# A change to a kernel

A Trainium2 kernel in raw Bass. Each change is traced through the code before it is run; then its result is given, and at the end why.

## The inputs

The reference program's inputs, by name, type and shape:

~~~text
x: float32 [16, 128, 1024]
ctx_4096: float32 [16, 128, 1024]
mask_SxS2_bk0: bool [128, 128]
L0_xattn_w_q: float32 [1024, 1024]
L0_xattn_w_k: float32 [256, 1024]
L0_xattn_w_v: float32 [256, 1024]
L0_xattn_w_out: float32 [1024, 1024]
L0_ffn_w12: float32 [2048, 1024]
L0_ffn_b12: float32 [2048]
L0_ffn_w3: float32 [1024, 1024]
L0_ffn_b3: float32 [1024]
~~~

## The kernel

This version passes the check below. Parts that the changes do not touch are left out, as marked.

~~~python
from contextlib import ExitStack
import concourse.bass as bass
from concourse import mybir
F32 = mybir.dt.float32
F16 = mybir.dt.float16
BF16 = mybir.dt.bfloat16
U32 = mybir.dt.uint32
U8 = mybir.dt.uint8
ALU = mybir.AluOpType
ACT = mybir.ActivationFunctionType
AX_X = mybir.AxisListType.X
RMAX = bass.bass_isa.ReduceOp.max
P = 128
D = 1024
KC = D // P
SEQ = 128
HEADS, GROUPS, DH = 32, 8, 32
HPG = HEADS // GROUPS
KV = GROUPS * DH
TOK = 16 * SEQ
U = 2
AB = U * SEQ
NB = TOK // AB
FB = 512
NF = TOK // FB
FT = FB // P
M = D
MC = M // P
HALF = 512
EPS = 1e-5
VW = DH + 2
EXPONENT = 0x7F800000
MASKED = -(2.0 ** 100)
XN_SCALE = 2.0 ** 8
W_SCALE = 2.0 ** 13
Q_FACTOR = 2.0 ** -13 * DH ** -0.5
KV_FACTOR = 2.0 ** -20
C_SCORE = 2.0 ** -14
C_OUT = 2.0 ** -19
C_HID = 2.0 ** -21
C_FFN = 2.0 ** -26
NDMA_STACK = 12
def xattn_ffn(nc, x, ctx_t, mask, wq_t, wk_t, wv_t, wo_t, w12_t, b12_t, w3_t, b3_row, out):
    x_blocks = x.rearrange("(b u p) d -> b p u d", b=NB, p=P)
    x1_dram = nc.dram_tensor("x1_scratch", (TOK, D), F32, kind="Internal").ap()
# ... lines 46 to 48 left out
    def at(blocks, i):
        return blocks[bass.ds(i, 1)].rearrange("o p u d -> (o p) u d")
    with ExitStack() as stack:
        def sb(name, shape, dt):
            return stack.enter_context(nc.sbuf_tensor(name, shape, dt))
        def sem(name):
            return stack.enter_context(nc.semaphore(name))
# ... lines 56 to 59 left out
        def carve(arena, at_, n, dt=F16):
            w = n * (2 if dt is F32 else 1)
            v = arena[:, at_:at_ + w]
            return (v.bitcast(dt) if dt is F32 else v), at_ + w
# ... lines 64 to 96 left out
        score = sb("score", [P, 4, U, HPG * SEQ], F32)
# ... lines 98 to 104 left out
        yn = yn.rearrange("p (s c n) -> p s c n", s=2, c=KC)
        hid, o = carve(arena_work, o, 2 * MC * FB)
        hid = hid.rearrange("p (s c n) -> p s c n", s=2, c=MC)
        y_res, o = carve(arena_work, o, FT * D, F32)
        y_res = y_res.rearrange("p (u d) -> p u d", u=FT)
        assert o <= arena_work.shape[1], o
        silu = prob_t[:, :, :, :, :].rearrange("p a b c d -> p (a b c d)")[:, 0:2 * 2 * FB].bitcast(F32) \
            .rearrange("p (r n) -> p r n", r=2)
        gated = score[:, 0, :, :]
        b3_all = score[:, 2, :, :].rearrange("p u n -> p (u n)")
        ident = sb("ident", [P, P], F32)
        mask_u8 = sb("mask_u8", [P, SEQ], U8)
        mask_add = sb("mask_add", [P, SEQ], F32)
        b12 = sb("b12", [P, 2 * MC], F32)
        b2_scaled = sb("b2_scaled", [P, MC], F32)
        NW = 5 + 2 + 4 + MC + 4
        NSCALE = NW - (MC - 1)
        CH_K, CH_V, CH_O = 3, 6, 7
        CH_12, CH_3 = CH_O + 4, CH_O + 4 + MC
        w_max = sb("w_max", [P, NSCALE], F32)
        w_top = sb("w_top", [P, NSCALE], F32)
        w_exp = sb("w_exp", [P, NSCALE], F32)
        w_inv = sb("w_inv", [P, NSCALE], F32)
        w_scale = sb("w_scale", [P, NSCALE], F32)
        ctx_max = sb("ctx_max", [P, 1], F32)
# ... lines 130 to 145 left out
        row_max = sb("row_max", [P, 4, U * HPG], F32)
        neg_max = sb("neg_max", [P, 4, U * HPG], F32)
# ... lines 148 to 156 left out
        bank = [stack.enter_context(nc.psum_tensor(f"bank{i}", [P, HALF], F32)) for i in range(8)]
        B_SCORE, B_TURN, B_AV, B_ATTN_T, B_DENSE = bank[0:2], bank[2:4], bank[4], bank[5], bank[6:8]
        B_FFN = bank[4:8]
        B_XT = bank[0:4]
        s_mask, s_b12, s_b3 = sem("mask_loaded"), sem("b12_loaded"), sem("b3_loaded")
        s_wload = [sem(f"weights_loaded_{i}") for i in range(8)]
        s_wload += [sem(f"weights_loaded_{i}") if i in (11, 14, 15) else None for i in range(8, 16)]
        s_wlook, s_w12max, s_w12init = sem("w12_looked_at"), sem("w12_max_step"), sem("w12_max_init")
        s_wmax, s_wtop, s_wscale = sem("w_max_done"), sem("w_top_done"), sem("w_scale_done")
        s_wrow, s_wone, s_ctxrow, s_ctxone = sem("w_max_turned"), sem("w_one_done"), sem("ctx_turned"), sem("ctx_one_done")
        s_whi, s_wready = sem("w_hi_done"), sem("w_ready")
        s_wscaled, s_wpool = sem("w_scaled_on_pool"), sem("w_ready_on_pool")
        s_ident, s_vinit, s_ones = sem("ident_done"), sem("v_init_done"), sem("ones_done")
        s_xfirst = sem("first_row_tile_loaded")
        s_xload, s_ctxload, s_xres = sem("x_loaded"), sem("ctx_loaded"), sem("x_res_loaded")
        s_ctxmax, s_ctxtop, s_ctxscale = sem("ctx_max_done"), sem("ctx_top_done"), sem("ctx_scale_done")
        s_ctxhi, s_ctx = sem("ctx_hi_done"), sem("ctx_ready")
        s_norm, s_stat, s_var, s_rstd = sem("norm_done"), sem("stats_done"), sem("var_done"), sem("rstd_done")
        s_xt, s_xthi, s_xn = sem("x_turned"), sem("xn_hi_done"), sem("xn_ready")
        s_dense, s_dhi, s_dread = sem("dense_done"), sem("dense_hi_done"), sem("dense_read")
        s_qst = [sem("q_stack_loaded_0"), sem("q_stack_loaded_1")]
        s_kst = sem("k_stack_loaded")
        s_score, s_sread, s_neg, s_prob = sem("score_done"), sem("score_read"), sem("neg_max_done"), sem("prob_done")
        s_pt, s_pthi, s_ptread = sem("prob_turned"), sem("prob_t_hi_done"), sem("prob_t_ready")
        s_av, s_inv, s_avread = sem("av_done"), sem("inv_sum_done"), sem("attn_ready")
# ... lines 182 to 193 left out
        def dense0(t):
            return 0 if isinstance(t, int) and t == 0 else 16 * t - 4
        STEPS = GROUPS + 4
        CTX_SCALE_AT = 2
        ROWS_AT, ROWS_AT_END = GROUPS, 6
        FIRST = (0, 1, 2, 3, 6, 7, 8, 9, 4, 5, 10, 11)
        def ch_q(m):
            return (0, 1, 2, 2, 4, 4, 5, 5)[m]
        def parts(n):
            return 2 if n in (2, 4, 5) else 1
        def parts_before(n):
            return sum(parts(k) for k in range(n))
        def place(t, unit):
            return FIRST[unit] if isinstance(t, int) and t == 0 else unit
        def alone(engine):
            engine.sem_inc(s_alone, 1)
        chunks = []
        def q_pair(m, slot):
            chunks.append((ch_q(m), wq_t[m:m + 2].rearrange("k p n -> p k n"), slot, 2,
                           wq[:, 0, m:m + 2].rearrange("p m c o -> p (m c) o"),
                           wq[:, 1, m:m + 2].rearrange("p m c o -> p (m c) o")))
# ... lines 215 to 237 left out
        def stage(n):
            _, _, slot, width, _, _ = chunks[n]
            if slot >= 8:
                return arena_in[:, 4096 * (slot - 8):4096 * (slot - 7)].bitcast(F32)
            if slot >= 4:
                flat = score[:, :, :, :].rearrange("p m u n -> p (m u n)")
                return flat[:, (slot - 4) * 1024:(slot - 4 + width) * 1024]
            return wstage[:, slot * 1024:(slot + width) * 1024]
        def scale_of(n):
            return n if n <= CH_12 else CH_12 if n < CH_3 else n - (MC - 1)
        def col(n):
            return slice(scale_of(n), scale_of(n) + 1)
        W_OUT_SUM_AT = {0: CH_O, 1: CH_O + 1, 5: CH_O + 2, 6: CH_O + 3}
        W_OUT_TOP_AT = {2: CH_O, 3: CH_O + 1, 6: CH_O + 2, 7: CH_O + 3}
        W_OUT_AT = {3: CH_O, 4: CH_O + 1, 7: CH_O + 2, 8: CH_O + 3}
        TOP_ORDER = (0, 1, "ctx", 2, 3, 4, 5, 6)
        def top_bank(n):
            return (B_AV, B_ATTN_T)[TOP_ORDER.index(n) % 2] if n in TOP_ORDER else B_ATTN_T
# ... lines 256 to 258 left out
        def ready(n, part=None):
            if n in W12_ON_POOL:
                return s_wpool, W12_ON_POOL.index(n) + 1
            whole = sum(parts(k) for k in range(n) if k not in W12_ON_POOL)
            return s_wready, whole + (parts(n) if part is None else part + 1)
        def half_of(n, part):
            _, _, _, width, hi, lo = chunks[n]
            src = stage(n)
            if parts(n) == 1:
                return src.rearrange("p (c o) -> p c o", c=KC), hi, lo
            src = src.rearrange("p (c o) -> p c o", c=2 * KC)[:, KC * part:KC * part + KC]
            return src, hi[:, KC * part:KC * part + KC], lo[:, KC * part:KC * part + KC]
        def split_in(t):
            if isinstance(t, int) and t == 1:
                return W_OUT_AT
            if isinstance(t, int) and t == NB - 1:
                return W12_AT
            if isinstance(t, int) and t == NB:
                return W12_AT_END
            return {}
        def rows_dst(t):
            if isinstance(t, int) and t >= NB:
                return yn[:, :, :, AB * (t - NB):AB * (t - NB) + AB]
            return xn
        @block.sync
        def _(sp):
            def load_chunk(n):
                for last in sorted(set(w_arrival[n][0])):
                    sp.wait_ge(*ready(last))
                if n == CH_12 + 2:
                    sp.wait_ge(s_dense, dense0(NB - 1) + GROUPS)
                if n in (CH_12 + 5, CH_12 + 6):
                    sp.wait_ge(s_dense, dense0(NB - 1) + GROUPS + 4)
                dst = stage(n) if parts(n) == 1 else stage(n).rearrange("p (k n) -> p k n", k=2)
                sp.dma_start(dst, chunks[n][1]).then_inc(s_wload[chunks[n][2]], 16)
            def load_ctx(t):
                sp.wait_ge(s_ctx, 4 * t)
                alone(sp)
                sp.dma_start(ctx_in[:, :], ctx_t[bass.ds(t, 1)].rearrange("o p n -> (o p) n")).then_inc(s_ctxload, 16)
            def stack_q(t, half):
                sp.wait_ge(s_dread, dense0(t) + place(t, 4 * half + 3) + 1)
                for j in range(HPG):
                    for r, part in ((0, 0), (1, 1), (2, 0)):
                        sp.dma_start(q_stack[DH * r:DH * r + DH, 4 * half:4 * half + 4, j, :],
                                     q_part[DH * j:DH * j + DH, half, part]).then_inc(s_qst[half], 16)
            def stack_k(t):
                sp.wait_ge(s_dread, dense0(t) + place(t, GROUPS + 1) + 1)
                for g in range(4):
                    for r, part in ((0, 0), (1, 0), (2, 1)):
                        sp.dma_start(k_stack[DH * r:DH * r + DH, :, g, :],
                                     k_part[DH * g:DH * g + DH, part]).then_inc(s_kst, 16)
            def load_x(t):
                sp.wait_ge(s_xt, 4 * t)
                alone(sp)
                rows = at(x1_blocks, t - NB) if isinstance(t, int) and t >= NB else at(x_blocks, t)
                sp.dma_start(x_in, rows).then_inc(s_xload, 16)
            def store_x1(t):
                sp.wait_ge(s_dread, dense0(t + 1) if not (isinstance(t, int) and t == NB) else dense0(t) + 4)
                alone(sp)
                sp.dma_start(at(x1_blocks, t - 1), x_res).then_inc(s_x1, 16)
                if not (isinstance(t, int) and t == NB):
                    sp.wait_ge(s_x1, 16 * t)
                    alone(sp)
                    sp.dma_start(x_res, at(x_blocks, t)).then_inc(s_xres, 16)
            def iteration(t, early=(), late=(), tail=()):
                load_x(t + 1)
                for n in early:
                    load_chunk(n)
                for half in range(2):
                    sp.wait_ge(s_score, 16 * (t - 1) + 8 * half + 8)
                    alone(sp)
                    stack_q(t, half)
                    if half == 0 and not (isinstance(t, int) and t == NB - 1):
                        load_ctx(t + 1)
                for n in late:
                    load_chunk(n)
                sp.wait_ge(s_score, 16 * t)
                alone(sp)
                stack_k(t)
                for n in tail:
                    load_chunk(n)
# ... lines 340 to 346 left out
            load_x(1)
            sp.dma_start(mask_u8[:, :], mask).then_inc(s_mask, 16)
            stack_q(0, 0)
            load_ctx(1)
# ... lines 351 to 393 left out
            load_chunk(CH_3 + 1)
            sp.wait_ge(s_pt, 16 * NB)
            sp.dma_start(b3_all, b3_row.broadcast_to([P, D])).then_inc(s_b3, 16)
            sp.wait_ge(s_dense, dense0(NB) + 4)
            sp.dma_start(y_res, at(x1_ffn, 0)).then_inc(s_yres, 16)
# ... lines 399 to 403 left out
        def _(pool):
            def top(n):
                pool.wait_ge(s_wmax, scale_of(n) + 1)
                pool.partition_all_reduce(w_top[:, col(n)], w_max[:, col(n)], P, RMAX).then_inc(s_wtop, 1)
            def chunk_lo(n):
                _, _, _, _, hi, lo = chunks[n]
                i = W12_ON_POOL.index(n)
                src = stage(n)
                pool.wait_ge(s_whi, parts_before(n) + 1)
                pool.tensor_tensor(src, src, w_scale[:, col(n)].broadcast_to([P, src.shape[1]]), ALU.mult)\
                    .then_inc(s_wscaled, 1)
                pool.wait_ge(s_wscaled, i + 1)
                pool.tensor_tensor(lo, src.rearrange("p (c o) -> p c o", c=KC), hi, ALU.subtract)\
                    .then_inc(s_wpool, 1)
            def root(n, r):
                pool.wait_ge(s_var, n + 1)
                pool.tensor_tensor(rstd[:, r:r + 1], var_scaled[:, r:r + 1], minus_half[:, :], ALU.pow)\
                    .then_inc(s_rstd, 1)
            def split_ctx(t, k):
# ... lines 423 to 425 left out
                if k == 0:
                    pool.wait_ge(s_ctxscale, t + 1)
                    if not (isinstance(t, int) and t == 0):
                        pool.wait_ge(s_dense, dense0(t))
                pool.tensor_tensor(hi, ctx_in[:, cols], spread, ALU.mult).then_inc(s_ctxhi, 1)
                pool.wait_ge(s_ctxhi, 8 * t + 2 * k + 1)
                pool.tensor_tensor(ctx_in[:, cols], ctx_in[:, cols], spread, ALU.mult).then_inc(s_ctxhi, 1)
                pool.wait_ge(s_ctxhi, 8 * t + 2 * k + 2)
                pool.tensor_tensor(lo, ctx_in[:, cols], hi, ALU.subtract).then_inc(s_ctx, 1)
            def iteration(t, tops=(), los=(), los_after=()):
                if not (isinstance(t, int) and t == NB):
                    for k in range(4):
                        split_ctx(t, k)
                for n in tops:
                    top(n)
                for n in los:
                    chunk_lo(n)
                for u in range(U):
                    root(2 * t + 2 + u, u)
                for n in los_after:
                    chunk_lo(n)
            pool.memset(ident[:, :], 0.0).then_inc(s_ident, 1)
            pool.wait_ge(s_ident, 1)
            pool.affine_select(out=ident[:, :], in_=ident[:, :], compare_op=ALU.not_equal, fill=1.0, base=0,
# ... lines 450 to 470 left out
            def ffn_block(f, prefetch):
                for u in range(FT):
                    if isinstance(f, int) and f == 0:
                        top(CH_3 + u)
                    if prefetch:
                        root(2 * NB + FT * (f + 1) + u, u % 2)
                pool.wait_ge(s_yres, 16 * f + 16)
                for u in range(FT):
                    ins = pool.tensor_tensor(y_res[:, u], y_res[:, u], b3_all, ALU.add)
                ins.then_inc(s_yresb, 1)
            ffn_block(0, True)
            with pool.Fori(1, NF - 1) as f:
# ... lines 483 to 485 left out
        def _(act):
            w12_free = {CH_12: GROUPS, CH_12 + 4: GROUPS + 1, CH_12 + 5: GROUPS + 2, CH_12 + 6: GROUPS + 4}
            def high(n, part=0):
                slot = chunks[n][2]
                src, hi, _ = half_of(n, part)
                act.wait_ge(s_wload[slot], w_arrival[n][1])
                act.wait_ge(s_wscale, scale_of(n) + 1)
                if n in (CH_12 + 3, CH_12 + 6, CH_12 + 7):
                    act.wait_ge(*ready(n - 1))
                if n in w12_free:
                    act.wait_ge(s_dense, dense0(NB - 1) + w12_free[n])
                if n == CH_3:
                    act.wait_ge(s_dense, dense0(NB) + 4)
                act.activation(hi, src, ACT.Copy, scale=w_scale[:, col(n)]).then_inc(s_whi, 1)
            def chunk_sum(n):
                _, _, slot, _, hi, _ = chunks[n]
                act.wait_ge(s_wload[slot], w_arrival[n][1])
                act.activation(hi.bitcast(BF16), stage(n).rearrange("p (c o) -> p c o", c=KC * parts(n)), ACT.Abs,
                               accum_out=w_max[:, col(n)]).then_inc(s_wmax, 1)
            def turned_hi(t):
                for q in range(4):
                    u, h = q // 2, q % 2
                    act.wait_ge(s_xt, 4 * t + q + 1)
                    if q == 0 and isinstance(t, int) and t == NB:
                        for r in range(2):
                            act.wait_ge(s_qst[r], 16 * NDMA_STACK * NB)
                    if q == 0 and not (isinstance(t, int) and t in (0, NB + 1)):
                        act.wait_ge(s_dense, dense0(t - 1) + place(t - 1, GROUPS - 1) + 1)
                    act.activation(rows_dst(t)[:, 0, 4 * h:4 * h + 4, P * u:P * u + P],
                                   B_XT[q][:, :].rearrange("p (c n) -> p c n", c=4), ACT.Copy).then_inc(s_xthi, 1)
            def q_hi(t, m):
                if m % 4 == 0 and not (isinstance(t, int) and t == 0):
                    act.wait_ge(s_qst[m // 4], 16 * NDMA_STACK * t)
                act.wait_ge(s_dense, dense0(t) + place(t, m) + 1)
                act.activation(q_part[:, m // 4, 0, m % 4], B_DENSE[m % 2][:, 0:AB], ACT.Copy,
                               scale=Q_FACTOR).then_inc(s_dhi, 1)
            def k_hi(t, b):
                if b == 0 and not (isinstance(t, int) and t == 0):
                    act.wait_ge(s_kst, 16 * NDMA_STACK * t)
                act.wait_ge(s_dense, dense0(t) + place(t, GROUPS + b) + 1)
                act.activation(k_part[:, 0, b], B_DENSE[b][:, 0:AB], ACT.Copy, scale=KV_FACTOR).then_inc(s_dhi, 1)
            def v_hi(t, u, attend):
                if u == 0 and attend:
                    act.wait_ge(s_av, 8 * t)
                act.wait_ge(s_dense, dense0(t) + place(t, GROUPS + 2 + u) + 1)
                act.activation(v_aug[:, 0, u, :, 0:DH], B_DENSE[u][:, 0:KV].rearrange("p (g w) -> p g w", g=GROUPS),
                               ACT.Copy, scale=KV_FACTOR).then_inc(s_dhi, 1)
            def exps(a, m, u):
                act.wait_ge(s_neg, 8 * a + m + 1)
                for j in range(HPG):
                    s = score[:, m % 4, u, SEQ * j:SEQ * j + SEQ]
                    ins = act.activation(s, s, ACT.Exp, bias=neg_max[:, m % 4, HPG * u + j:HPG * u + j + 1],
                                         scale=c_score[:, m:m + 1])
                ins.then_inc(s_prob, 1)
            def prob_hi(a, m):
                for u in range(U):
                    if u == 0 and m >= 2:
                        act.wait_ge(s_av, 8 * a + m - 1)
                    act.wait_ge(s_pt, 16 * a + 2 * m + u + 1)
                    act.activation(prob_t[:, m % 2, 0, u], B_TURN[u][:, :], ACT.Copy).then_inc(s_pthi, 1)
            def attn_hi(t, m):
                a = t - 1
                act.wait_ge(s_ot, 8 * a + m + 1)
                if m == 0:
                    act.wait_ge(s_dense, dense0(t))
                act.activation(attn_t[:, 0, m], B_ATTN_T[:, 0:AB], ACT.Copy).then_inc(s_othi, 1)
            def iteration(t, project, attend):
                a = t - 1
                split = split_in(t)
                for s in range(STEPS):
                    if attend and 1 <= s <= GROUPS:
                        exps(a, s - 1, 0)
                    if attend and 2 <= s < GROUPS + 2:
                        prob_hi(a, s - 2)
                    if s in split:
                        high(split[s])
                    if attend and 4 <= s:
                        attn_hi(t, s - 4)
                    if project and 1 <= s <= GROUPS:
                        q_hi(t, s - 1)
                    if attend and 1 <= s <= GROUPS:
                        exps(a, s - 1, 1)
                    if project and s in (GROUPS + 1, GROUPS + 2):
                        k_hi(t, s - GROUPS - 1)
                    if isinstance(t, int) and t == 1 and s in W_OUT_SUM_AT:
                        chunk_sum(W_OUT_SUM_AT[s])
                if project:
                    v_hi(t, 0, attend)
                    v_hi(t, 1, attend)
                turned_hi(t + 1)
                if STEPS in split:
                    high(split[STEPS])
            chunk_sum(0)
            chunk_sum(1)
# ... lines 580 to 614 left out
            def y_hi(f):
                for q in range(8):
                    act.wait_ge(s_yt, 8 * (f - 1) + q + 1)
                    if q == 0:
                        act.wait_ge(s_h, 16 * f)
                    act.activation(yn[:, 0, 4 * (q % 2):4 * (q % 2) + 4, P * (q // 2):P * (q // 2) + P],
                                   B_XT[q % 4][:, :].rearrange("p (c n) -> p c n", c=4), ACT.Copy).then_inc(s_ythi, 1)
# ... lines 622 to 642 left out
        def _(pe):
            def turn_top(n):
                pe.wait_ge(s_wmax, n + 1)
                if n in TOP_ORDER:
                    k = TOP_ORDER.index(n)
                    if k >= 2 and TOP_ORDER[k - 2] == "ctx":
                        pe.wait_ge(s_ctxscale, 1)
                    elif k >= 2:
                        pe.wait_ge(s_wscale, TOP_ORDER[k - 2] + 1)
                else:
                    pe.wait_ge(s_wscale, n)
                pe.transpose(top_bank(n)[0:1, 0:P], w_max[:, col(n)], ident[:, :]).then_inc(s_wrow, 1)
            def spread_top(n):
                pe.wait_ge(s_wone, n + 1)
                pe.matmul(top_bank(n)[:, 0:1], ones[:, :], w_one[:, n:n + 1], start=True, stop=True).then_inc(s_wtop, 1)
            def turn_ctx_top(t):
                pe.wait_ge(s_ctxmax, t + 1)
                if isinstance(t, int) and t == 0:
                    pe.wait_ge(s_wscale, 2)
                dst = top_bank("ctx") if isinstance(t, int) and t == 0 else B_AV
                pe.transpose(dst[0:1, 0:P], ctx_max[:, :], ident[:, :]).then_inc(s_ctxrow, 1)
            def spread_ctx_top(t):
                pe.wait_ge(s_ctxone, t + 1)
                dst = top_bank("ctx") if isinstance(t, int) and t == 0 else B_AV
                pe.matmul(dst[:, 0:1], ones[:, :], ctx_one[:, :], start=True, stop=True).then_inc(s_ctxtop, 1)
            def product(dst, lhs, rhs, before=None):
                for c in range(KC):
                    if before:
                        before(c)
                    for n, (a, b) in enumerate(((0, 0), (0, 1), (1, 0))):
                        ins = pe.matmul(dst, lhs(a, c), rhs(b, c), start=(c == 0 and n == 0),
                                        stop=(c == KC - 1 and n == 2))
                return ins
            def dense(t, k, dst, lhs, rhs, before=None):
                if not (isinstance(t, int) and t == 0 and k < 2):
                    pe.wait_ge(s_dread, dense0(t) + k - 1)
                product(dst, lhs, rhs, before).then_inc(s_dense, 1)
            def q_proj(t, m, before=None):
                if isinstance(t, int) and t == 0:
                    pe.wait_ge(*ready(ch_q(m), m % 2 if parts(ch_q(m)) == 2 else None))
                if m == 0:
                    pe.wait_ge(s_xn, 4 * t + 4)
                dense(t, place(t, m), B_DENSE[m % 2][:, 0:AB], lambda s, c: wq[:, s, m, c], lambda s, c: xn[:, s, c],
                      before)
            def k_proj(t, b, before=None):
                if b == 0:
                    pe.wait_ge(s_ctx, 4 * t + 4)
                    if isinstance(t, int) and t == 0:
                        pe.wait_ge(*ready(CH_K))
                dense(t, place(t, GROUPS + b), B_DENSE[b][:, 0:AB], lambda s, c: wk[:, s, c, P * b:P * b + P],
                      lambda s, c: ctx[:, s, c], before)
            def v_proj(t, u):
                if isinstance(t, int) and t == 0:
                    pe.wait_ge(*ready(CH_V))
                dense(t, place(t, GROUPS + 2 + u), B_DENSE[u][:, 0:KV], lambda s, c: ctx[:, s, c, P * u:P * u + P],
                      lambda s, c: wv[:, s, c])
            def scores(t, m):
                a = t - 1
                if m == 0:
                    pe.wait_ge(s_kst, 16 * NDMA_STACK * t)
                    pe.wait_ge(s_xn, 4 * t + 4)
                if m % 4 == 0:
                    pe.wait_ge(s_qst[m // 4], 16 * NDMA_STACK * t)
                for u in range(U):
                    if m >= 1:
                        pe.wait_ge(s_sread, 16 * a + 2 * m + u - 1)
                    for j in range(HPG):
                        ins = pe.matmul(B_SCORE[u][:, SEQ * j:SEQ * j + SEQ],
                                        q_stack[0:3 * DH, m, j, SEQ * u:SEQ * u + SEQ],
                                        k_stack[0:3 * DH, m // 4, m % 4, SEQ * u:SEQ * u + SEQ],
                                        start=True, stop=True)
                    ins.then_inc(s_score, 1)
            def turn_prob(a, m):
                for u in range(U):
                    pe.wait_ge(s_prob, 16 * a + 2 * m + u + 1)
                    if m >= 1:
                        pe.wait_ge(s_ptread, 16 * a + 2 * m + u - 1)
                    for j in range(HPG):
                        ins = pe.transpose(B_TURN[u][:, SEQ * j:SEQ * j + SEQ],
                                           score[:, m % 4, u, SEQ * j:SEQ * j + SEQ], ident[:, :])
                    ins.then_inc(s_pt, 1)
            def weigh(t, m):
                a = t - 1
# ... lines 726 to 730 left out
                for u in range(U):
                    for j in range(HPG):
                        dst = B_AV[:, VW * (HPG * u + j):VW * (HPG * u + j) + VW]
                        for n, (p, v) in enumerate(((0, 0), (0, 1), (1, 0))):
                            ins = pe.matmul(dst, prob_t[:, m % 2, p, u, SEQ * j:SEQ * j + SEQ], v_aug[:, v, u, m],
                                            start=(n == 0), stop=(n == 2))
                ins.then_inc(s_av, 1)
            def turn_attn(a, m, with_top=None):
                pe.wait_ge(s_avread, 8 * a + m + 1)
                if m >= 1:
                    pe.wait_ge(s_otread, 8 * a + m)
                if with_top is not None:
                    pe.wait_ge(s_wscale, with_top + 1)
                for u in range(U):
                    ins = pe.transpose(B_ATTN_T[:, P * u:P * u + P], attn[:, m % 2, P * u:P * u + P], ident[:, :])
                ins.then_inc(s_ot, 1)
            def turn_x(t, attend):
                for q in range(4):
                    u, h = q // 2, q % 2
                    if q == 2 and isinstance(t, int) and t == 0:
                        turn_top(0)
                    if h == 0:
                        pe.wait_ge(s_norm, 2 * t + u + 1)
                    if attend and q == 0:
                        pe.wait_ge(s_sread, 16 * (t - 1))
                    if attend and q == 2:
                        pe.wait_ge(s_ptread, 16 * (t - 1))
                    for c in range(4):
                        ins = pe.transpose(B_XT[q][:, P * c:P * c + P],
                                           x_in[:, u, P * (4 * h + c):P * (4 * h + c) + P], ident[:, :])
                    ins.then_inc(s_xt, 1)
            def out_proj(t, q, k):
                a = t - 1
                h, u = q // 2, q % 2
                if q == 0:
                    pe.wait_ge(s_otread, 8 * a + 8)
                if isinstance(t, int) and t == 1 and u == 0:
                    pe.wait_ge(*ready(CH_O + 2 * h + 1))
                dense(t, k, B_DENSE[q % 2][:, :], lambda s, c: attn_t[:, s, c, P * u:P * u + P],
                      lambda s, c: wo[:, h, s, c])
            def iteration(t, project, attend):
                a = t - 1
                for s in range(STEPS):
                    if not project and s < 4:
                        out_proj(t - 1, s, 12 + s)
                    if attend and s < GROUPS:
                        scores(t, s)
                    if isinstance(t, int) and t == 1 and s in W_OUT_TOP_AT:
                        if s >= 5:
                            pe.wait_ge(s_otread, s - 4)
                        turn_top(W_OUT_TOP_AT[s])
                    if project and s == CTX_SCALE_AT - 1:
                        turn_ctx_top(t)
                    if project and s == CTX_SCALE_AT:
                        spread_ctx_top(t)
                    if attend and 2 <= s < GROUPS + 2:
                        turn_prob(a, s - 2)
                    if attend and 3 <= s < GROUPS + 3:
                        weigh(t, s - 3)
                    if isinstance(t, int) and t == 1 and s in W_OUT_TOP_AT:
                        spread_top(W_OUT_TOP_AT[s])
                    if attend and 4 <= s:
                        turn_attn(a, s - 4, W_OUT_TOP_AT.get(s) if isinstance(t, int) and t == 1 else None)
                    if project:
                        if s < GROUPS:
                            q_proj(t, s)
                        elif s < GROUPS + 2:
                            k_proj(t, s - GROUPS)
                        else:
                            v_proj(t, s - GROUPS - 2)
                turn_x(t + 1, attend)
                if not (isinstance(t, int) and t == NB - 1):
                    for q in range(4):
                        out_proj(t, q, 12 + q if project else q)
# ... lines 805 to 811 left out
            def top_in(n):
                def before(c):
                    if c == 3:
                        turn_top(n)
                    if c == 6:
                        spread_top(n)
                return before
# ... lines 819 to 823 left out
            spread_top(2)
            q_proj(0, 2, top_in(CH_K))
            q_proj(0, 3)
            k_proj(0, 0, top_in(4))
            k_proj(0, 1)
            q_proj(0, 4, top_in(5))
            q_proj(0, 5)
            q_proj(0, 6, top_in(CH_V))
            q_proj(0, 7)
            turn_x(1, False)
            for u in range(U):
                v_proj(0, u)
            iteration(1, True, True)
            with pe.Fori(2, NB - 1) as t:
                iteration(t, True, True)
            iteration(NB - 1, True, True)
            iteration(NB, False, True)
            def turn_y(f, half):
                for q in range(4 * half, 4 * half + 4):
                    u, h = q // 2, q % 2
                    if h == 0:
                        pe.wait_ge(s_norm, 2 * NB + FT * f + u + 1)
                    if q >= 4:
                        pe.wait_ge(s_yn, 8 * (f - 1) + q - 3)
                    for c in range(4):
                        ins = pe.transpose(B_XT[q % 4][:, P * c:P * c + P],
                                           y_in[:, u, P * (4 * h + c):P * (4 * h + c) + P], ident[:, :])
                    ins.then_inc(s_yt, 1)
            def ffn_block(f, prefetch):
                start = isinstance(f, int) and f == 0
# ... lines 854 to 883 left out
                    def last_hidden(c):
                        if q == 0 and c == KC - 1:
                            pe.wait_ge(s_hid, 8 * f + MC)
# ... lines 887 to 895 left out
        def _(dve):
            links = [0]
            def link(ins):
                ins.then_inc(s_chain, 1)
                links[0] += 1
                dve.wait_ge(s_chain, links[0])
            def chunk_max(n):
                slot = chunks[n][2]
                dve.wait_ge(s_wload[slot], w_arrival[n][1])
                dve.tensor_reduce(w_max[:, col(n)], stage(n), AX_X, ALU.max, apply_absolute_value=True)\
                   .then_inc(s_wmax, 1)
            def chunk_scale(n):
                c = col(n)
                if n < CH_12:
                    dve.wait_ge(s_wrow, n + 1)
                    dve.tensor_reduce(w_one[:, n:n + 1], top_bank(n)[0:1, 0:P], AX_X, ALU.max).then_inc(s_wone, 1)
                dve.wait_ge(s_wtop, scale_of(n) + 1)
                link(dve.tensor_scalar(w_top[:, c], top_bank(n)[:, 0:1] if n < CH_12 else w_top[:, c], 2.0 ** -100,
                                       None, ALU.max))
                link(dve.tensor_scalar(w_exp[:, c].bitcast(U32), w_top[:, c].bitcast(U32), EXPONENT, None,
                                       ALU.bitwise_and))
                link(dve.reciprocal(w_inv[:, c], w_exp[:, c]))
                dve.tensor_scalar(w_scale[:, c], w_inv[:, c], W_SCALE, None, ALU.mult).then_inc(s_wscale, 1)
            def chunk_lo(n, part=0):
                src, hi, lo = half_of(n, part)
                dve.wait_ge(s_whi, parts_before(n) + part + 1)
                dve.scalar_tensor_tensor(out=lo, in0=src, scalar=w_scale[:, col(n)], in1=hi,
                                         op0=ALU.mult, op1=ALU.subtract).then_inc(s_wready, 1)
            def row_stats(row_tile, n, r):
                for h in range(2):
                    ins = dve.bn_stats(stats[:, h, :], row_tile[:, HALF * h:HALF * h + HALF])
                ins.then_inc(s_stat, 1)
                dve.wait_ge(s_stat, 2 * n + 1)
                alone(dve)
                dve.bn_aggr(moments[:, r], stats[:, :, :].rearrange("p a b -> p (a b)")).then_inc(s_stat, 1)
                dve.wait_ge(s_stat, 2 * n + 2)
                dve.tensor_scalar(var_scaled[:, r:r + 1], moments[:, r, 1:2], EPS,
                                  XN_SCALE ** -2, ALU.add, ALU.mult).then_inc(s_var, 1)
            def normalise(row_tile, n, r):
                dve.wait_ge(s_rstd, n + 1)
                dve.tensor_scalar(row_tile, row_tile, moments[:, r, 0:1], rstd[:, r:r + 1],
                                  ALU.subtract, ALU.mult).then_inc(s_norm, 1)
            def turned_lo(t):
                for q in range(4):
                    u, h = q // 2, q % 2
                    dve.wait_ge(s_xthi, 4 * t + q + 1)
                    dst = (slice(None), slice(4 * h, 4 * h + 4), slice(P * u, P * u + P))
                    dve.tensor_tensor(rows_dst(t)[:, 1][dst], B_XT[q][:, :].rearrange("p (c n) -> p c n", c=4),
                                      rows_dst(t)[:, 0][dst], ALU.subtract).then_inc(s_xn, 1)
            def low(dst, src, factor, hi, n_hi):
                dve.wait_ge(s_dhi, n_hi)
                dve.scalar_tensor_tensor(out=dst, in0=src, scalar=factor, in1=hi, op0=ALU.mult, op1=ALU.subtract)\
                   .then_inc(s_dread, 1)
            def q_lo(t, m):
                low(q_part[:, m // 4, 1, m % 4], B_DENSE[m % 2][:, 0:AB], Q_FACTOR,
                    q_part[:, m // 4, 0, m % 4], 12 * t + place(t, m) + 1)
            def k_lo(t, b):
                low(k_part[:, 1, b], B_DENSE[b][:, 0:AB], KV_FACTOR, k_part[:, 0, b], 12 * t + place(t, GROUPS + b) + 1)
            def v_lo(t, u):
                low(v_aug[:, 1, u, :, 0:DH], B_DENSE[u][:, 0:KV].rearrange("p (g w) -> p g w", g=GROUPS), KV_FACTOR,
                    v_aug[:, 0, u, :, 0:DH], 12 * t + place(t, GROUPS + 2 + u) + 1)
            def row_maxima(a, m):
                for u in range(U):
                    if u == 0 and m >= 4:
                        dve.wait_ge(s_pt, 16 * a + 2 * m - 6)
                    dve.wait_ge(s_score, 16 * a + 2 * m + u + 1)
                    alone(dve)
                    for j in range(HPG):
                        ins = dve.tensor_tensor_reduce(
                            score[:, m % 4, u, SEQ * j:SEQ * j + SEQ], B_SCORE[u][:, SEQ * j:SEQ * j + SEQ],
                            mask_add[:, :], 1.0, MASKED * 2, ALU.add, ALU.max,
                            row_max[:, m % 4, HPG * u + j:HPG * u + j + 1])
                    ins.then_inc(s_sread, 1)
                dve.wait_ge(s_sread, 16 * a + 2 * m + 2)
                dve.tensor_scalar(neg_max[:, m % 4, :], row_max[:, m % 4, :], c_neg[:, m:m + 1], None, ALU.mult)\
                   .then_inc(s_neg, 1)
            def prob_lo(a, m):
                for u in range(U):
                    dve.wait_ge(s_pthi, 16 * a + 2 * m + u + 1)
                    dve.tensor_tensor(prob_t[:, m % 2, 1, u], B_TURN[u][:, :], prob_t[:, m % 2, 0, u], ALU.subtract)\
                       .then_inc(s_ptread, 1)
            def divide(a, m):
                av = B_AV[:, 0:VW * U * HPG].rearrange("p (h w) -> p h w", w=VW)
                dve.wait_ge(s_av, 8 * a + m + 1)
                dve.reciprocal(inv_sum[:, :].rearrange("p (h o) -> p h o", o=1), av[:, :, DH:DH + 1])\
                   .then_inc(s_inv, 1)
                dve.wait_ge(s_inv, 8 * a + m + 1)
                if m >= 2:
                    dve.wait_ge(s_ot, 8 * a + m - 1)
                dve.tensor_tensor(attn[:, m % 2, :].rearrange("p (h w) -> p h w", w=DH), av[:, :, 0:DH],
                                  inv_sum[:, :].rearrange("p (h o) -> p h o", o=1).broadcast_to([P, U * HPG, DH]),
                                  ALU.mult).then_inc(s_avread, 1)
            def attn_lo(a, m):
                dve.wait_ge(s_othi, 8 * a + m + 1)
                dve.tensor_tensor(attn_t[:, 1, m], B_ATTN_T[:, 0:AB], attn_t[:, 0, m], ALU.subtract)\
                   .then_inc(s_otread, 1)
# ... lines 992 to 1006 left out
            def output_scales(t):
                dve.tensor_scalar(c_out[:, :], out_base[:, :], ctx_exp_kept[:, 0:1], None, ALU.mult)\
                   .then_inc(s_cout, 1)
                dve.wait_ge(s_cout, t)
            def residual(t, q, k):
                h, u = q // 2, q % 2
                if q == 0:
                    dve.wait_ge(s_xres, 16 * t)
                dve.wait_ge(s_dense, dense0(t) + k + 1)
                for n in range(2):
                    cols = x_res[:, u, HALF * h + 256 * n:HALF * h + 256 * n + 256]
                    ins = dve.scalar_tensor_tensor(out=cols, in0=B_DENSE[q % 2][:, 256 * n:256 * n + 256],
                                                   scalar=c_out[:, 2 * h + n:2 * h + n + 1], in1=cols,
                                                   op0=ALU.mult, op1=ALU.add)
                ins.then_inc(s_dread, 1)
            def block_scales(t):
                if isinstance(t, int) and t == NB:
                    dve.wait_ge(s_prob, 16 * (t - 1))
                else:
                    dve.wait_ge(s_dread, dense0(t))
                dve.tensor_scalar(c_score[:, :], score_base[:, :], ctx_exp[:, 0:1], None, ALU.mult)
                dve.tensor_scalar(c_neg[:, :], score_base[:, :], ctx_exp[:, 0:1], -1.0, ALU.mult, ALU.mult)
                dve.tensor_scalar(ctx_exp_kept[:, :], ctx_exp[:, :], 1.0, None, ALU.mult).then_inc(s_scales, 1)
                dve.wait_ge(s_scales, t)
            def ctx_max_of(t):
                dve.wait_ge(s_ctxload, 16 * t + 16)
                dve.tensor_reduce(ctx_max[:, :], ctx_in[:, :], AX_X, ALU.max, apply_absolute_value=True)\
                   .then_inc(s_ctxmax, 1)
            def ctx_one_of(t):
                dve.wait_ge(s_ctxrow, t + 1)
                src = top_bank("ctx") if isinstance(t, int) and t == 0 else B_AV
                dve.tensor_reduce(ctx_one[:, :], src[0:1, 0:P], AX_X, ALU.max).then_inc(s_ctxone, 1)
            def ctx_scale_of(t):
                dve.wait_ge(s_ctxtop, t + 1)
                src = top_bank("ctx") if isinstance(t, int) and t == 0 else B_AV
                dve.tensor_scalar(ctx_top[:, :], src[:, 0:1], 2.0 ** -100, None, ALU.max).then_inc(s_ctxstep, 1)
                dve.wait_ge(s_ctxstep, 3 * t + 1)
                dve.tensor_scalar(ctx_exp[:, :].bitcast(U32), ctx_top[:, :].bitcast(U32), EXPONENT, None,
                                  ALU.bitwise_and).then_inc(s_ctxstep, 1)
                dve.wait_ge(s_ctxstep, 3 * t + 2)
                dve.reciprocal(ctx_inv[:, :], ctx_exp[:, :]).then_inc(s_ctxstep, 1)
                dve.wait_ge(s_ctxstep, 3 * t + 3)
                dve.tensor_scalar(ctx_scale[:, :], ctx_inv[:, :], W_SCALE, None, ALU.mult).then_inc(s_ctxscale, 1)
            def look_at_w12(t):
                dve.wait_ge(s_wlook, 16 * (t - 1))
                dve.tensor_reduce(w12_part[:, :], wstage[:, :], AX_X, ALU.max, apply_absolute_value=True)\
                   .then_inc(s_w12max, 1)
                dve.wait_ge(s_w12max, 2 * t - 3)
                top12 = w_max[:, col(CH_12)]
                dve.tensor_tensor(top12, top12, w12_part[:, :], ALU.max).then_inc(s_w12max, 1)
            def iteration(t, project, attend):
                a = t - 1
                split = split_in(t)
# ... lines 1060 to 1158 left out
            row_stats(x_in[:, 1], 3, 1)
            normalise(x_in[:, 0], 2, 0)
            q_lo(0, 7)
            normalise(x_in[:, 1], 3, 1)
            turned_lo(1)
            v_lo(0, 0)
            v_lo(0, 1)
            for m, wide in ((0, 1), (1, 1), (2, 2), (4, 2), (6, 2)):
                n = ch_q(m)
                link(dve.tensor_scalar(score_base[:, m:m + wide], w_exp[:, n:n + 1].broadcast_to([P, wide]),
                                       w_exp[:, CH_K:CH_K + 1], C_SCORE, ALU.mult, ALU.mult))
            dve.wait_ge(s_mask, 16)
            link(dve.tensor_scalar(mask_add[:, :], mask_u8[:, :], -1.0, -MASKED, ALU.add, ALU.mult))
            iteration(1, True, True)
            dve.wait_ge(s_w12init, 1)
            with dve.Fori(2, NB - 1) as t:
                iteration(t, True, True)
            iteration(NB - 1, True, True)
            dve.wait_ge(s_b12, 16)
            dve.tensor_reduce(bound[:, 1:2], b12[:, :], AX_X, ALU.max, apply_absolute_value=True).then_inc(s_bmax, 1)
            iteration(NB, False, True)
            def y_stats(f, u):
                if u == 0:
                    dve.wait_ge(s_yload, 16 * f)
                row_stats(y_in[:, u], 2 * NB + FT * f + u, u % 2)
            def y_norm(f, u):
                normalise(y_in[:, u], 2 * NB + FT * f + u, u % 2)
            def y_lo(f):
                for q in range(8):
                    dve.wait_ge(s_ythi, 8 * (f - 1) + q + 1)
                    dst = (slice(None), slice(4 * (q % 2), 4 * (q % 2) + 4), slice(P * (q // 2), P * (q // 2) + P))
                    dve.tensor_tensor(yn[:, 1][dst], B_XT[q % 4][:, :].rearrange("p (c n) -> p c n", c=4),
                                      yn[:, 0][dst], ALU.subtract).then_inc(s_yn, 1)
            def ffn_block(f, prefetch):
                start = isinstance(f, int) and f == 0
                for m in range(MC):
# ... lines 1195 to 1198 left out
                    dve.scalar_tensor_tensor(out=gated[:, m % 2], in0=B_FFN[2 * (m % 2) + 1][:, :],
                                             scalar=b2_scaled[:, m:m + 1], in1=silu[:, m % 2], op0=ALU.add,
                                             op1=ALU.mult).then_inc(s_gated, 1)
                    dve.wait_ge(s_hhi, 8 * f + m + 1)
                    dve.scalar_tensor_tensor(out=hid[:, 1, m], in0=gated[:, m % 2], scalar=hid_scale[:, 0:1],
                                             in1=hid[:, 0, m], op0=ALU.mult, op1=ALU.subtract).then_inc(s_hid, 1)
                    if start and 2 <= m < 6:
                        chunk_lo(CH_3 + m - 2)
# ... lines 1207 to 1212 left out
                if start:
                    dve.tensor_scalar(c_ffn[:, :], w_exp[:, scale_of(CH_3):NSCALE], bound[:, 5:6], C_FFN,
                                      ALU.mult, ALU.mult).then_inc(s_const3, 1)
                    dve.wait_ge(s_const3, 1)
                if prefetch:
                    y_lo(f + 1)
                dve.wait_ge(s_yresb, f + 1)
                for q in range(8):
                    u, h = q // 2, q % 2
                    dve.wait_ge(s_y, 8 * f + q + 1)
                    for k in range(2):
                        cols = y_res[:, u, HALF * h + 256 * k:HALF * h + 256 * k + 256]
                        ins = dve.scalar_tensor_tensor(out=cols, in0=B_FFN[q % 4][:, 256 * k:256 * k + 256],
                                                       scalar=c_ffn[:, 2 * h + k:2 * h + k + 1], in1=cols,
                                                       op0=ALU.mult, op1=ALU.add)
                    ins.then_inc(s_yread, 1)
            ffn_block(0, True)
            with dve.Fori(1, NF - 1) as f:
                ffn_block(f, True)
            ffn_block(NF - 1, False)
_OUT = (16, 128, 1024)
def kernel(x, ctx_4096, mask_SxS2_bk0, L0_xattn_w_q, L0_xattn_w_k, L0_xattn_w_v, L0_xattn_w_out, L0_ffn_w12,
# ... lines 1235 to 1238 left out
    def cols(w, n):
        w = np.asarray(w)
        return np.ascontiguousarray(w.reshape(w.shape[0] // n, n, KC, P).transpose(0, 3, 2, 1))\
            .reshape(w.shape[0] // n, P, KC * n)
# ... lines 1243 to 1258 left out
    args = [nc.dram_tensor(name, a.shape, mybir.dt.from_np(a.dtype), kind="ExternalInput").ap()
            for name, a in arrays.items()]
    out = nc.dram_tensor("out", (TOK, D), F32, kind="ExternalOutput").ap()
# ... lines 1262 to 1265 left out
~~~

## The check

Each version is built for the chip and then run in the instruction-level simulator with its race detector on. The run must end, and the outputs must be finite and agree with the reference within bounds. A version can fail by a data race, a semaphore race, a deadlock, NaN or inf, wrong values, a read of memory that it has not written, or a refusal by the build. The simulator fills memory that was never written with NaN and refuses most reads of bytes that still belong to an earlier tile. The race detector takes semaphore waits and drains, with what follows from them, as order. Queue order serves between TensorE's matmuls and transposes, except in the row-tile case below; on another engine it does not order a compute instruction's write after an earlier compute instruction's read, whatever the distance. It also counts as data races, when nothing orders them, two engines on one PSUM bank and 32-partition quadrant, reads included; two matmuls from different row tiles of one tiling mode into one bank and quadrant; and two Pool instructions in which different Q7 cores both read or both write the same 16 partitions, the cores being counted from each operand's start partition. A wait on an engine's compute instruction covers its earlier compute instructions. Most reads of SBUF or PSUM bytes last written under another tensor's name are refused, padding included.

## Change 1, to the kernel above

~~~diff
--- before.py
+++ after.py
@@ -114,7 +114,8 @@
         b3_all = score[:, 2, :, :].rearrange("p u n -> p (u n)")
         ident = sb("ident", [P, P], F32)
         mask_u8 = sb("mask_u8", [P, SEQ], U8)
-        mask_add = sb("mask_add", [P, SEQ], F32)
+        mask_bf = sb("mask_bf", [P, SEQ], BF16)
+        ident_bf = sb("ident_bf", [P, P], BF16)
         b12 = sb("b12", [P, 2 * MC], F32)
         b2_scaled = sb("b2_scaled", [P, MC], F32)
         NW = 5 + 2 + 4 + MC + 4
@@ -166,6 +167,7 @@
         s_wrow, s_wone, s_ctxrow, s_ctxone = sem("w_max_turned"), sem("w_one_done"), sem("ctx_turned"), sem("ctx_one_done")
         s_whi, s_wready = sem("w_hi_done"), sem("w_ready")
         s_wscaled, s_wpool = sem("w_scaled_on_pool"), sem("w_ready_on_pool")
+        s_mbf = sem("mask_bf_done")
         s_ident, s_vinit, s_ones = sem("ident_done"), sem("v_init_done"), sem("ones_done")
         s_xfirst = sem("first_row_tile_loaded")
         s_xload, s_ctxload, s_xres = sem("x_loaded"), sem("ctx_loaded"), sem("x_res_loaded")
@@ -532,9 +534,11 @@
                                ACT.Copy, scale=KV_FACTOR).then_inc(s_dhi, 1)
             def exps(a, m, u):
                 act.wait_ge(s_neg, 8 * a + m + 1)
+                if u == 0 and m >= 4:
+                    act.wait_ge(s_pt, 16 * a + 2 * m - 6)
                 for j in range(HPG):
-                    s = score[:, m % 4, u, SEQ * j:SEQ * j + SEQ]
-                    ins = act.activation(s, s, ACT.Exp, bias=neg_max[:, m % 4, HPG * u + j:HPG * u + j + 1],
+                    ins = act.activation(score[:, m % 4, u, SEQ * j:SEQ * j + SEQ],
+                                         B_SCORE[u][:, SEQ * j:SEQ * j + SEQ], ACT.Exp, bias=neg_max[:, m % 4, HPG * u + j:HPG * u + j + 1],
                                          scale=c_score[:, m:m + 1])
                 ins.then_inc(s_prob, 1)
             def prob_hi(a, m):
@@ -553,8 +557,6 @@
                 a = t - 1
                 split = split_in(t)
                 for s in range(STEPS):
-                    if attend and 1 <= s <= GROUPS:
-                        exps(a, s - 1, 0)
                     if attend and 2 <= s < GROUPS + 2:
                         prob_hi(a, s - 2)
                     if s in split:
@@ -563,8 +565,9 @@
                         attn_hi(t, s - 4)
                     if project and 1 <= s <= GROUPS:
                         q_hi(t, s - 1)
-                    if attend and 1 <= s <= GROUPS:
-                        exps(a, s - 1, 1)
+                    if attend and s < GROUPS:
+                        exps(a, s, 0)
+                        exps(a, s, 1)
                     if project and s in (GROUPS + 1, GROUPS + 2):
                         k_hi(t, s - GROUPS - 1)
                     if isinstance(t, int) and t == 1 and s in W_OUT_SUM_AT:
@@ -705,12 +708,15 @@
                     pe.wait_ge(s_qst[m // 4], 16 * NDMA_STACK * t)
                 for u in range(U):
                     if m >= 1:
-                        pe.wait_ge(s_sread, 16 * a + 2 * m + u - 1)
+                        pe.wait_ge(s_prob, 16 * a + 2 * m + u - 1)
+                    pe.matmul(B_SCORE[u][:, :].rearrange("p (j n) -> p j n", j=HPG), ident_bf[:, :],
+                              mask_bf[:, :].rearrange("p (o n) -> p o n", o=1).broadcast_to([P, HPG, SEQ]),
+                              start=True, stop=False)
                     for j in range(HPG):
                         ins = pe.matmul(B_SCORE[u][:, SEQ * j:SEQ * j + SEQ],
                                         q_stack[0:3 * DH, m, j, SEQ * u:SEQ * u + SEQ],
                                         k_stack[0:3 * DH, m // 4, m % 4, SEQ * u:SEQ * u + SEQ],
-                                        start=True, stop=True)
+                                        start=False, stop=j == HPG - 1)
                     ins.then_inc(s_score, 1)
             def turn_prob(a, m):
                 for u in range(U):
@@ -752,7 +758,7 @@
                     if h == 0:
                         pe.wait_ge(s_norm, 2 * t + u + 1)
                     if attend and q == 0:
-                        pe.wait_ge(s_sread, 16 * (t - 1))
+                        pe.wait_ge(s_prob, 16 * (t - 1))
                     if attend and q == 2:
                         pe.wait_ge(s_ptread, 16 * (t - 1))
                     for c in range(4):
@@ -833,6 +839,7 @@
             turn_x(1, False)
             for u in range(U):
                 v_proj(0, u)
+            pe.wait_ge(s_mbf, 2)
             iteration(1, True, True)
             with pe.Fori(2, NB - 1) as t:
                 iteration(t, True, True)
@@ -956,16 +963,10 @@
                     v_aug[:, 0, u, :, 0:DH], 12 * t + place(t, GROUPS + 2 + u) + 1)
             def row_maxima(a, m):
                 for u in range(U):
-                    if u == 0 and m >= 4:
-                        dve.wait_ge(s_pt, 16 * a + 2 * m - 6)
                     dve.wait_ge(s_score, 16 * a + 2 * m + u + 1)
-                    alone(dve)
-                    for j in range(HPG):
-                        ins = dve.tensor_tensor_reduce(
-                            score[:, m % 4, u, SEQ * j:SEQ * j + SEQ], B_SCORE[u][:, SEQ * j:SEQ * j + SEQ],
-                            mask_add[:, :], 1.0, MASKED * 2, ALU.add, ALU.max,
-                            row_max[:, m % 4, HPG * u + j:HPG * u + j + 1])
-                    ins.then_inc(s_sread, 1)
+                    dve.tensor_reduce(row_max[:, m % 4, HPG * u:HPG * u + HPG],
+                                      B_SCORE[u][:, :].rearrange("p (j n) -> p j n", j=HPG), AX_X,
+                                      ALU.max).then_inc(s_sread, 1)
                 dve.wait_ge(s_sread, 16 * a + 2 * m + 2)
                 dve.tensor_scalar(neg_max[:, m % 4, :], row_max[:, m % 4, :], c_neg[:, m:m + 1], None, ALU.mult)\
                    .then_inc(s_neg, 1)
@@ -1168,7 +1169,8 @@
                 link(dve.tensor_scalar(score_base[:, m:m + wide], w_exp[:, n:n + 1].broadcast_to([P, wide]),
                                        w_exp[:, CH_K:CH_K + 1], C_SCORE, ALU.mult, ALU.mult))
             dve.wait_ge(s_mask, 16)
-            link(dve.tensor_scalar(mask_add[:, :], mask_u8[:, :], -1.0, -MASKED, ALU.add, ALU.mult))
+            dve.tensor_copy(ident_bf[:, :], ident[:, :]).then_inc(s_mbf, 1)
+            dve.tensor_scalar(mask_bf[:, :], mask_u8[:, :], -1.0, -MASKED, ALU.add, ALU.mult).then_inc(s_mbf, 1)
             iteration(1, True, True)
             dve.wait_ge(s_w12init, 1)
             with dve.Fori(2, NB - 1) as t:
~~~

### Trace

1. The diff, hunk by hunk.
 - `mask_add` (F32) goes; `mask_bf` and `ident_bf` (BF16, [128,128]) come.
 - New semaphore `s_mbf`.
 - `exps` takes the `s_pt` wait, reads `B_SCORE[u]` (banks 0, 1) and writes `score`.
 - ACT's `iteration`: `exps(a, s, 0/1)` now sits at the end of step s, instead of in two places in step s+1.
 - `scores`: waits on `s_prob` instead of `s_sread`, adds a mask matmul, and the four products accumulate.
 - `turn_x` q=0 waits on `s_prob`.
 - PE waits for `s_mbf` 2 before `iteration(1, ...)`.
 - `row_maxima`: `tensor_reduce` of a bank; the `s_pt` wait and `alone(dve)` go.
 - DVE writes `ident_bf` and `mask_bf`, each incrementing `s_mbf`; one `link` goes.

2. New buffers and their first writes. 128 × 4 B = 512 B per partition leave and 2 × 256 B arrive, so there is no growth. `tensor_copy(ident_bf, ident)` reads what Pool wrote. DVE has already consumed `s_wrow` results, which PE made by transposing with `ident`, so that chain orders the read. `mask_u8` is covered by `dve.wait_ge(s_mask, 16)`. PE reads both after `s_mbf` 2; both increments come from DVE, in order. DVE reaches them after `v_lo(0, 1)`, and PE has issued `v_proj(0, 1)` before its wait, so no cycle arises. The removed `link` guarded `mask_add` only, and `links[0]` stays consistent.

3. Values. For mask 0: (0 − 1) · 2^100 = −2^100, exact in bf16; for mask 1 it is 0. Identity times mask gives out[p, n] = mask[p, n], with the query on the partition, as `mask_add` had. Does the accumulation work? The mask matmul has `start=True` over all 512 columns of the bank. The Trainium skill's PSUM page says such a matmul clears the bits of the whole 2 KiB bank and sets those it writes; later matmuls without the flag add. The four products cover columns 0..127 to 384..511 with `start=False`, so each adds once. A masked entry becomes −2^100, as before. The same page says `last_mm` has no effect on hardware, so `stop` on j=3 alone does not alter sums.

4. Operand rules. Output [128,4,128] matches the moving operand [128,4,128] with a zero step in the middle; 512 fp32 columns fill one bank. Both operands are bf16. Could K=128 and K=96 count as different row tiles? Both start at partition 0, and a 96-row product does not fit the 64-row tiling, so both use the full array; queue order then serves. ACT and DVE may read fp32 from PSUM. The reduce maps [128,4,128] to [128,4] along X, which fits `row_max[:, m % 4, HPG * u:HPG * u + HPG]`.

5. Banks 0 and 1. With a=0: `row_maxima(0, 0)` waits for `s_score` 1 and 2, then sets `s_neg` 1 after `s_sread` 2. ACT `exps(0, 0, u)` waits for `s_neg` 1, so both DVE reads are over: no two-reader conflict. PE `scores` m=1, u=0 waits for `s_prob` 1, u=1 for 2; these are exactly exps(0,0) and exps(0,1). For m=7: 13 and 14, again exps of m=6. While DVE reads bank 0 for m=1, ACT may still read bank 1 for m=0; different banks. `row_maxima` u=1 waits for a score that itself waited on that exps.

6. Block edges. `turn_x(t + 1)` at q=0 waits for `s_prob` 16·t, all exps of block t−1, before writing banks 0 and 1. `scores(t, 0)` waits for `s_xn` 4t+4, the last DVE read of the turned rows, which follows ACT's `turned_hi` reads. This closes at both ends.

7. `score` now has ACT as its sole attention writer. Reuse at m=4: `s_pt` 16a+2, both halves of `turn_prob(a, 0)`; at m=7: 16a+8, m=3. For m<4 of a later block: ACT's `turned_hi` waited for `s_xt` of a `turn_x` that follows every `turn_prob` on PE. Does the first block overwrite staged weights still being read? DVE's `chunk_lo` reads precede `s_neg` 1, and ACT's own `high` reads are covered because `chunk_lo` waits on `s_whi`. `chunk_sum` reads are covered through `s_wmax`, PE and back. PE reads `score` after `s_prob`.

8. Losing `s_pt` in `row_maxima`: what protects `neg_max` and `row_max` at m=4? Its `s_score` wait implies `scores` m=4 saw `s_prob` of m=3, at 16a+7 or more, hence exps of m=0 done. The same chain runs through `s_neg`, so the earlier DVE read of `row_max` is ordered too. `alone(dve)` was an increment of `s_alone`; `ctx_max_of` already puts a register-valued wait straight before a `tensor_reduce`. `exps` with two waits has the shape of `prob_hi`.

9. Deadlock: PE step s needs exps(s−1), at the end of ACT step s−1. Before it on ACT come, besides the `high` of a split, prob_hi(s−3), attn_hi(s−5) and q_hi(s−2), these three needing PE steps s−1, s−1 and s−2, all earlier in PE's order. At s=1, exps(0) needs only `scores` 0 and DVE. At s=7, exps(6) needs turn_prob(2), PE step 4. At t=1, `chunk_sum` at step 0 follows exps(0); PE's `turn_top(CH_O)` is at step 2. Sum at 6 feeds PE step 7, after `scores(7)`, which needs only exps(6): no cycle.

10. DVE's `iteration` order is left out. The old `scores(s)` already required `row_maxima(s−1)` before PE step s, and every printed ACT producer of step s−1 except `k_hi` and `chunk_sum` precedes exps there. The `chunk_sum` results return through later PE steps. `W12_AT` is also left out; for `CH_12`, `w12_free` asks for `s_dense` +8, the product at PE step 7, which needs exps(6) and not exps(7), so a split of `CH_12` at step 7 or later does not cycle.

11. Remaining consumers: `c_score` is rewritten in `block_scales` after `s_dread` of the last projections or `s_prob`, both after the exps of the old block. `b3_all` loads after `s_pt` 16·NB, past the last exps write.

12. Weighing: no fault was found. The riskiest new access is ACT reading `B_SCORE` beside DVE and PE, closed by `act.wait_ge(s_neg, 8 * a + m + 1)` and `pe.wait_ge(s_prob, 16 * a + 2 * m + u - 1)`. The remaining risk is the unprinted DVE order. The forecast is that the version passes.

Verdict before the run: it passes the check (chance of passing: 84 in 100).

### Result

The version passed the check.

## Why change 1 passed

A near version deadlocked:

~~~text
DeadlockException: Deadlock detected!
simulate(): machine quiescent with 39 timeline(s) still parked — deadlock:
  core 0 I-121: parked on SemWait { wait: SyncWait { sync_type: semaphore, id: 125, ant_name: Some("w_ready"), wait_mode: sem_ge_imm, wait_value: Some(11), wait_reg: None }, receive_overhead_ns: 0 }
  core 0 I-2314: parked on SemWait { wait: SyncWait { sync_type: semaphore, id: 157, ant_name: Some("prob_done"), wait_mode: sem_ge_imm, wait_value: Some(4), wait_reg: None }, receive_overhead_ns: 29 }
[cut]
~~~

From that version to this one:

~~~diff
--- before.py
+++ after.py
@@ -558,6 +558,4 @@
                 split = split_in(t)
                 for s in range(STEPS):
-                    if attend and 1 <= s <= GROUPS:
-                        exps(a, s - 1, 0)
                     if attend and 2 <= s < GROUPS + 2:
                         prob_hi(a, s - 2)
@@ -568,6 +566,7 @@
                     if project and 1 <= s <= GROUPS:
                         q_hi(t, s - 1)
-                    if attend and 1 <= s <= GROUPS:
-                        exps(a, s - 1, 1)
+                    if attend and s < GROUPS:
+                        exps(a, s, 0)
+                        exps(a, s, 1)
                     if project and s in (GROUPS + 1, GROUPS + 2):
                         k_hi(t, s - GROUPS - 1)
~~~

The riskiest point is the new PE wait in `scores`, `pe.wait_ge(s_prob, 16 * a + 2 * m + u - 1)`. PE step s now needs both halves of `exps` for s−1 before it can issue its own `turn_prob(a, s - 2)`.

In the near version, `exps(a, s - 1, 1)` stood in ACT step s, behind `prob_hi(a, s - 2)`. Take a=0, s=2. PE at m=2, u=1 waits for 4. ACT has raised `s_prob` to 3 with `exps(a, 1, 0)`. It then stands in `prob_hi(a, 0)`, waiting for `s_pt` 1. That comes from `turn_prob(a, 0)`, which PE issues in step 2 after `scores`. The message shows this value: `prob_done`, `wait_value: Some(4)`. The `w_ready` 11 wait is likely a bystander.

The version that passed issues `exps(a, s, 0)` and `exps(a, s, 1)` in ACT step s. The value 4 is then reached at the end of ACT step 1, before any `prob_hi`. In general, the ACT work ahead of them needs PE steps no later than s, and PE meets the wait only in step s+1.

The rule is in-order issue per engine plus the code's waits. The kernel before the change escaped because `scores` waited on `s_sread`, which DVE raises.

The trace in hindsight. Step 9 decided it: it put `exps(s−1)` at the end of ACT step s−1 and listed the PE steps needed before it. That is the order the near version lacked. Its counts hold, as do the wait values of step 5 (1 and 2, then 13 and 14) and step 7 (2 and 8). Step 10 rested on DVE's left-out `iteration` and on `W12_AT`. Step 7's claim that `chunk_lo` reads precede `s_neg` 1 rested partly on left-out lines. The pass settles both for the simulator. Step 4's reading that products of 128 and 96 rows share the full array gave no reported race; on a chip it was not run.

To carry over. When a wait on one engine is moved from one producer to another (here from DVE's `s_sread` to ACT's `s_prob`), list everything the new producer's queue issues ahead of that increment. Check that none of it needs work the waiting engine issues after the wait.
